# A change to a kernel

A Trainium2 kernel in raw Bass. Each change is traced through the code before it is run; then its result is given, and at the end why.

## The inputs

From the reference program:

~~~python
kernel_name = 'mk_decoder_postln_d1_seqx_r2_e2dfc6'
~~~

The reference program's inputs, by name, type and shape:

~~~text
x: float32 [2, 2048, 512]
ctx_1024: float32 [2, 77, 512]
mask_Bx1x1xS2_ff0: float32 [2, 1, 1, 77]
L0_attn_Wqkv: float32 [1536, 512]
L0_attn_Wout: float32 [512, 512]
L0_attn_bout: float32 [512]
L0_xattn_Wq: float32 [512, 512]
L0_xattn_bq: float32 [512]
L0_xattn_Wk: float32 [512, 512]
L0_xattn_bk: float32 [512]
L0_xattn_Wv: float32 [512, 512]
L0_xattn_bv: float32 [512]
L0_xattn_Wo: float32 [512, 512]
L0_xattn_bo: float32 [512]
L0_ffn_w1: float32 [8, 512, 256]
L0_ffn_b1: float32 [8, 256]
L0_ffn_w2: float32 [8, 256, 512]
L0_ffn_b2: float32 [8, 512]
L0_ffn_centroids: float32 [8, 512]
L0_ffn_w_route: float32 [8, 512]
~~~

## The kernel

This version passes the check below. Parts that the changes do not touch are left out, as marked.

~~~python
from contextlib import ExitStack
import concourse.bass as bass
from concourse import mybir
F32, F16, BF16 = mybir.dt.float32, mybir.dt.float16, mybir.dt.bfloat16
ALU, ACT, AX = mybir.AluOpType, mybir.ActivationFunctionType, mybir.AxisListType
B, T, D, H, DH = 2, 2048, 512, 16, 32
S2 = 77
E, DE = 8, 256
N = B * T
P = 128
KT = D // P
HG = P // DH
NG = H // HG
CH = 512
NC = N // CH
CPB = T // CH
TT = CH // P
FT = E * DE // P
EPS = 1e-5
NEG = -1e9
XS = 32.0
WS = 512.0
UN = 1.0 / (XS * WS)
# ... lines 24 to 28 left out
        self.sem, self.per = stack.enter_context(nc.semaphore(name)), per
    def lead(self, engine, made=0):
        engine.sem_inc(self.sem, self.per - made)
    def at(self, lap, k):
        return (lap + 1) * self.per + k + 1
def sems(nc, stack, name, n):
    return [stack.enter_context(nc.semaphore(f"{name}{s}")) for s in range(n)]
# ... lines 36 to 41 left out
def project(nc, S, xT, wqkvT, ctxT, wk, wv, woutT, wq, wo, w1, w2, centroids, routeT, smalls, bk, bv,
# ... lines 43 to 45 left out
    NB, NQ, NV, NU = 8, 4, 2, 2
    RAWS = 2
    KVC = B * S2
    half = lambda t: t.rearrange("p t n -> p (t n)")
# ... lines 50 to 55 left out
    NP = len(pieces)
# ... lines 57 to 60 left out
    ITEMS = []
# ... lines 62 to 69 left out
        who = "act" if ITEMS[n][0] == "key" else "dve"
        return who, sum(("act" if kind == "key" else "dve") == who for kind, _, _ in ITEMS[:n + 1])
    with ExitStack() as stack:
        sb = lambda *a: stack.enter_context(nc.sbuf_tensor(*a))
        sem = lambda name: stack.enter_context(nc.semaphore(name))
# ... lines 75 to 93 left out
        w_loaded = sems(nc, stack, "w_loaded", 3)
# ... lines 95 to 102 left out
        prod_ready, hi_ready, dve_took, act_took = (sem(n) for n in (
            "prod_ready", "hi_ready", "dve_took", "act_took"))
        piece_hi, piece_lo = sem("piece_hi"), sem("piece_lo")
        consts, cleared, squared, norm_ready, cent_ready, route_ready = (sem(n) for n in (
            "consts", "cleared", "squared", "norm_ready", "cent_ready", "route_ready"))
# ... lines 108 to 297 left out
                    nc.vector.tensor_scalar(S["route_p"][0][:], route_raw[:], WS, None,
                                            ALU.mult).then_inc(route_ready, 1)
                    dve.wait_ge(route_ready, 1)
                    nc.vector.scalar_tensor_tensor(S["route_p"][1][:], route_raw[:], WS, S["route_p"][0][:], ALU.mult,
                                                   ALU.subtract).then_inc(route_ready, 1)
        @block.tensor
        def _(pe):
            def product(n):
                if n >= NB:
                    who, count = taken(n - NB)
                    pe.wait_ge(act_took if who == "act" else dve_took, count)
                return prod[:, n % NB]
# ... lines 310 to 347 left out
def self_attention(nc, S, x_rows, q_parts, k_parts, v_rows, o_parts, inv_rows, first_chain):
# ... lines 349 to 361 left out
    NKU, NVU, NAUX = len(KU), len(VU), len(AUX)
    POOLED = [[n for n, (k, kt) in enumerate(KU) if k == c and (kt >= c * TT or kt % 3 != 2)]
              for c in range(CPB)]
    ADDS = [n for tiles in POOLED for n in tiles[1:]]
    NP = 5
    RING = 3
# ... lines 368 to 405 left out
        lead = 0.0
# ... lines 407 to 458 left out
    with ExitStack() as stack:
        sb = lambda *a: stack.enter_context(nc.sbuf_tensor(*a))
# ... lines 461 to 488 left out
        made, const_ready, factors_ready = (stack.enter_context(nc.semaphore(s)) for s in
# ... lines 490 to 501 left out
        added = Count(nc, stack, "added", 2 * len(ADDS))
# ... lines 503 to 569 left out
        def _(sp):
            def load(g, a, c):
                b, f = g // NG, (g % NG) * P
                cols = bass.ds(b * T + c * CH, CH)
# ... lines 574 to 582 left out
            def turn(i, n):
# ... lines 584 to 588 left out
            def step(i, s, first, end):
# ... lines 590 to 626 left out
            chain, _ = first_chain["work"]["sp"](sp)
# ... lines 628 to 641 left out
        def _(act):
# ... lines 643 to 647 left out
            def upper(i, n):
                k = n // NAUX * CPB + AUX[n % NAUX][1]
                slot = n % (2 * NAUX) % RING
# ... lines 651 to 654 left out
            def step(i, s, first, end):
# ... lines 656 to 688 left out
            chain, begin, _ = first_chain["work"]["act"](act)
# ... lines 690 to 695 left out
        def _(dve):
            for count in (s_read, max_ready, recips):
                count.lead(dve)
            def aux(i, n):
                what, c, unit = AUX[n % NAUX]
                slot = n % (2 * NAUX) % RING
# ... lines 702 to 722 left out
            def step(i, s, first, end):
# ... lines 724 to 731 left out
            chain, begin, _ = first_chain["work"]["dve"](dve)
# ... lines 733 to 738 left out
        def _(pe):
            for count in (st_ready, pv_done, den_ready, s_ready):
                count.lead(pe)
            def aux(i, n):
                what, c, unit = AUX[n % NAUX]
                k = n // NAUX * CPB + c
                slot, a = n % (2 * NAUX) % RING, k // CPB % 2
# ... lines 746 to 758 left out
            def scores(i, p):
                c, kt, h = VU[p % NVU]
                a, slot = p // NVU % 2, p % (2 * NVU) % RING
# ... lines 762 to 767 left out
                last = nc.tensor.matmul(st_ps[:, slot, off:], k_pair[a][:, h, kt * P:(kt + 1) * P],
                                        q_pair[a][:, c, h, off:], start=True, stop=not diagonal)
                if diagonal:
                    last = nc.tensor.matmul(st_ps[:, slot, off:off + P], ident[:], future[:], start=False, stop=True)
                last.then_inc(st_ready.sem, 1)
            heads = [slice(h * DH, (h + 1) * DH) for h in range(HG)]
            def values(i, k):
# ... lines 775 to 782 left out
                for h, out in enumerate(heads):
                    last = nc.tensor.matmul(o_ps[out, off:], v_sb[a][:, kt, out], probs[:, k % NP, h, off:],
# ... lines 785 to 787 left out
            def sums(i, k):
# ... lines 789 to 796 left out
                for h, out in enumerate(heads):
                    last = nc.tensor.matmul(den_ps[out, off:], ones[:], probs[:, k % NP, h, off:], start=opens,
                                            stop=whole and k % NKU == LAST_TILE[c])
                last.then_inc(pv_done.sem, 1)
            def totals(i, c):
# ... lines 802 to 805 left out
                for h, out in enumerate(heads):
                    last = nc.tensor.matmul(den_ps[out, :], ones[:], total[:, c % 2, h], start=opens, stop=True)
                last.then_inc(den_ready.sem, 1)
            def step(i, s, first, end):
# ... lines 810 to 829 left out
                    aux(i, n)
                for piece in first_at("pe", s, end):
                    chain(-1, 1, *piece)
            chain, begin, _ = first_chain["work"]["pe"](pe)
            begin()
            pe.wait_ge(const_ready, 2)
            for n in range(AHEAD):
                aux(0, n)
            pe.wait_ge(factors_ready, 2)
# ... lines 839 to 872 stand in the diff
    LOOPED = (NC - 2) // 2
    SECOND = STAGES.index("out2")
    VALUE = ("probs0", "probs1", "pv0", "probs2", "pv1", "probs3", "pv2", "pv3")
    value_at = [(89 + n, stage) for n, stage in enumerate(VALUE)]
    first_chain = {
        "sp": [(-40, "load"), (31, "turn")],
        "pool": [(-100, "rows"), (12, "out"), (62, "scores1"), (68, "scores2"), (74, "scores3")] + value_at,
        "act": [(24 + j, "turn1", j) for j in range(TT)] + [(39 + 3 * o, "query", o) for o in range(KT)]
        + [(59, "scores0"), (65, "scores1"), (69, "scores2"), (73, "scores3")] + value_at,
        "dve": [(-2, "out"), (14, "norm1"), (24, "turn1"), (52, "scores0"), (58, "scores1"), (64, "scores2"),
# ... lines 883 to 886 left out
    W = dict(S)
    x1, oT, soft = (W[k] for k in ("x1", "oT", "soft"))
# ... lines 889 to 895 left out
    def nth(uses, k):
        return uses[:k].count(uses[k])
    with ExitStack() as stack:
        sb = lambda *a: stack.enter_context(nc.sbuf_tensor(*a))
        keys = W["kv"][:, 0:NG * KS].rearrange("p (g n) -> p g n", g=NG)
        vals = W["kv"][0:S2, NG * KS:NG * KS + D]
        mask_sb = W["kv"][:, NG * KS + D:NG * KS + D + S2]
        stats, agg, rstd = sb("stats", [P, TT, 6], F32), sb("agg", [P, TT, 2], F32), sb("rstd", [P, TT], F32)
        smax, ssum = sb("smax", [P, TT, H], F32), sb("ssum", [P, TT, H], F32)
        def count(name, per):
            return Count(nc, stack, name, 2 * per)
        def sem(name):
# ... lines 908 to 914 stand in the diff
        hi_ready = count("hi_ready", TT + NG + TT)
        lo_ready = count("lo_ready", 2 * TT)
        turn_done = sem("turn_done")
        biased = count("biased", 2 * TT)
        summed, spread, varied = count("summed", 2 * TT), count("spread", 2 * TT), count("varied", 2)
        rooted = count("rooted", 2)
        normed = count("normed", 2 * TT)
        masked = count("masked", 1)
        smaxed, shifted, exped = count("smaxed", TT), count("shifted", TT), count("exped", TT)
        ssummed, inverted, probs_ready = count("ssummed", TT), count("inverted", TT), count("probs_ready", TT)
# ... lines 925 to 930 stand in the diff
        h_hi, h_lo = count("h_hi", 2 * E), count("h_lo", 2 * E)
        added = count("acc_added", TT * (E + 1))
        summed3, spread3, varied3 = count("summed3", TT), count("spread3", TT), count("varied3", 1)
        rooted3, normed3 = count("rooted3", 1), count("normed3", TT)
        def at(c, i, u, k):
            return c.at(i, u * (c.per // 2) + k)
        def chunk(i, u):
            return 2 * i + u + 1
        def chain_slot(i, u, k):
            return ((2 * i + u) * NUSE + k) % CB
        def chain_out(i, u, k):
            if in_first(i, u, k):
                return first_chain["banks"][:, k % FCB]
            return cps[:, chain_slot(i, u, k)]
        def in_first(i, u, k):
            return 2 * i + u < 0 and k < AT_O
        def experts_slot(i, u, f):
            return ((2 * i + u) * NUNIT + f) % FB
        def parity(u):
# ... lines 950 to 968 stand in the diff
            slot(LOOPED, 0)
            slot(LOOPED, 1, with_chain=False)
        def lead(engine, chain_counts, expert_counts):
            for c in chain_counts:
                c.lead(engine, made=c.per // 2)
            for c in expert_counts:
                c.lead(engine)
        def context_loader(engine):
            def load_context(n):
                b = n // CPB
                engine.dma_start(W["kv"][:, 0:NG * KS], k_blocks[bass.ds(b, 1)].rearrange(
                    "b p n -> (b p) n")).then_inc(kv_loaded, 16)
                engine.dma_start(vals, v_ctx[bass.ds(b, 1)].rearrange("b p n -> (b p) n")).then_inc(kv_loaded, 16)
                engine.dma_start(mask_sb, mask[bass.ds(b, 1)].rearrange("b a c s -> (b a c s)").partition_broadcast(
                    P)).then_inc(kv_loaded, 16)
            return load_context
        def turned_at(n, which):
            return 16 * TT * (2 * n + which + 1)
        def sp_work(sp):
            load_context = context_loader(sp)
            def turn(i, u, which):
                dst = x2T[parity(u)] if which else x1T
                for j in range(TT):
                    sp.wait_ge(lo_ready.sem, at(lo_ready, i, u, which * TT + j))
                    sp.dma_start(dst[:, :, :, j * P:(j + 1) * P].rearrange("p s t n -> p (s t) n"),
                                 row_parts[:, j].rearrange("p s n -> p (s n)"),
                                 transpose=True).then_inc(turn_done, 16)
            def store(i, u):
                sp.wait_ge(normed3.sem, at(normed3, i, u, TT - 1))
                sp.dma_start(out[bass.ds((chunk(i, u) - 1) * CH, CH), :].rearrange("(j p) d -> p j d", p=P),
                             x2[u][:]).then_inc(stored[u], 16)
            def first(what):
                if what == "load":
                    load_context(0)
                else:
# ... lines 1004 to 1010 stand in the diff
                        turn(i, u, 1)
                        store(i, u)
                turn(LOOPED, 0, 0)
                turn(LOOPED, 0, 1)
                store(LOOPED, 0)
                store(LOOPED, 1)
                for s in stored:
                    sp.wait_ge(s, stored_at(NC // 2))
            return first, rest
        def pool_work(pool):
            def begin():
                lead(pool, (biased, rooted, probs_ready, norm_rooted), (rooted3,))
            def add_row(row, j):
                nc.gpsimd.tensor_tensor(x1[:, j], x1[:, j], row[:], ALU.add).then_inc(biased.sem, 1)
# ... lines 1025 to 1030 left out
            def chain(i, u, stage):
# ... lines 1032 to 1036 left out
                elif stage.startswith("scores"):
                    at_end = int(stage[-1])
                    for j in ([at_end - 1] if at_end else []) + ([at_end] if at_end == TT - 1 else []):
                        pool.wait_ge(inverted.sem, at(inverted, i, u, j))
                        nc.gpsimd.tensor_tensor(soft[:, j], soft[:, j], ssum[:, j, :].rearrange(
                            "p (h a) -> p h a", a=1).broadcast_to([P, H, S2]), ALU.mult).then_inc(probs_ready.sem, 1)
                elif stage.startswith("pv"):
                    g = int(stage[-1])
                    pool.wait_ge(c_ready.sem, at(c_ready, i, u, AT_VAL[g]))
# ... lines 1046 to 1052 left out
                elif stage == "route":
                    pool.wait_ge(square_held.sem, at(square_held, i, u, 0))
                    nc.gpsimd.tensor_tensor(rnorm[:], square[:], power[:, 0:TT], ALU.pow).then_inc(norm_rooted.sem, 1)
            def finish(i, u):
                pool.wait_ge(varied3.sem, at(varied3, i, u, 0))
                root(rstd3[:], rooted3, TT)
            def rest():
                nc.gpsimd.memset(g_stack[:], 0.0).then_inc(zeroed, 1)
                nc.gpsimd.memset(b2_stack[:], 0.0).then_inc(zeroed, 1)
                run(pool, program(chain, finish=finish))
            return chain, begin, rest
# ... lines 1064 to 1070 stand in the diff
            def chain(i, u, stage, only=None):
                parts = range(TT) if only is None else [only]
                p = parity(u)
                if stage in ("turn1", "turn2"):
                    src, done = (x1, 0) if stage == "turn1" else (x2[p], TT)
                    for j in parts:
# ... lines 1077 to 1083 stand in the diff
                elif stage == "query":
                    for o in parts:
                        bank = wait_product(i, u, AT_Q + o)
                        nc.scalar.activation(xq[:, o], bank, ACT.Identity, bias=W["bq_sb"][:, o:o + 1],
                                             scale=UN).then_inc(act_read.sem, 1)
                elif stage.startswith("scores"):
                    j = int(stage[-1])
                    act.wait_ge(shifted.sem, at(shifted, i, u, j))
                    nc.scalar.activation(soft[:, j], soft[:, j], ACT.Exp).then_inc(exped.sem, 1)
                elif stage.startswith("probs"):
                    g = int(stage[-1])
                    for h in range(HG):
                        bank = wait_product(i, u, AT_TURN[g] + h)
                        nc.scalar.activation(turned(g)[:, h], bank[0:S2], ACT.Copy).then_inc(act_read.sem, 1)
                elif stage.startswith("pv"):
                    g = int(stage[-1])
                    bank = wait_product(i, u, AT_VAL[g])
                    nc.scalar.activation(oT[:, 0, g], bank, ACT.Copy, scale=XS).then_inc(hi_ready.sem, 1)
                elif stage == "route":
                    for j in range(TT):
                        act.wait_ge(normed.sem, at(normed, i, u, TT + j))
# ... lines 1105 to 1113 stand in the diff
                    act.wait_ge(f_ready.sem, at(f_ready, i, u, f))
                    act.wait_ge(h_lo.sem, at(h_lo, i, u, n - 2))
                    nc.scalar.activation(hidden[:, n % 2], fps[:, experts_slot(i, u, f)], ACT.Gelu,
                                         bias=W["b1_sb"][:, n:n + 1], scale=UN).then_inc(gelu_done.sem, 1)
                    act.wait_ge(gelu_done.sem, at(gelu_done, i, u, n))
                    if j == 0:
                        act.wait_ge(f_ready.sem, at(f_ready, i, u, UNITS.index(("expert", e - 2, TT - 1)) if e >= 2
# ... lines 1121 to 1126 stand in the diff
                    nc.scalar.activation(gT[:], fps[0:GS, experts_slot(i, u, f)].rearrange("e (j n) -> e j n", j=TT),
                                         ACT.Copy).then_inc(gate_read.sem, 1)
            def split_b2():
                act.wait_ge(zeroed, 2)
                act.wait_ge(b2_loaded, 48)
# ... lines 1132 to 1149 stand in the diff
            def lo_part(i, u, k, hi_index, dst, hi):
                bank = chain_out(i, u, k)
                dve.wait_ge(hi_ready.sem, at(hi_ready, i, u, hi_index))
                nc.vector.scalar_tensor_tensor(dst, bank, XS, hi, ALU.mult, ALU.subtract).then_inc(dve_read.sem, 1)
            def rows_lo(i, u, src, which, hi_index):
                for j in range(TT):
                    dve.wait_ge(hi_ready.sem, at(hi_ready, i, u, hi_index + j))
                    nc.vector.scalar_tensor_tensor(row_parts[:, j, 1], src[:, j], XS, row_parts[:, j, 0], ALU.mult,
                                                   ALU.subtract).then_inc(lo_ready.sem, 1)
            def spreads(rows, st, ag, rs, c, i, u, which, source, k0):
                c_sum, c_spread, c_var, _, _ = c
                for j in range(TT):
# ... lines 1162 to 1164 left out
                    nc.vector.bn_stats(st[:, j], rows[:, j]).then_inc(c_sum.sem, 1)
# ... lines 1166 to 1198 left out
            def chain(i, u, stage):
# ... lines 1200 to 1211 left out
                elif stage.startswith("scores"):
                    j = int(stage[-1])
                    if j == 0:
                        dve.wait_ge(kv_loaded, 48 * (chunk(i, u) + 1))
                        nc.vector.tensor_scalar(mask_sb, mask_sb, NEG, None, ALU.mult).then_inc(masked.sem, 1)
# ... lines 1217 to 1225 left out
                elif stage == "out2":
                    dve.wait_ge(stored[p], stored_at(i + u))
                    for j in range(TT):
                        dve.wait_ge(biased.sem, at(biased, i, u, TT + j))
                        bank = wait_product(i, u, AT_O + j)
                        nc.vector.scalar_tensor_tensor(x2[p][:, j], bank, UN, x1[:, j], ALU.mult,
                                                       ALU.add).then_inc(dve_read.sem, 1)
                    spreads(x2[p], stats, agg, rstd, chain_norm, i, u, 1, dve_read, nth(USES, AT_O))
                elif stage == "norm2":
                    norm(x2[p], agg, rstd, chain_norm, i, u, 1)
                elif stage == "turn2":
                    rows_lo(i, u, x2[p], 1, TT + NG)
# ... lines 1238 to 1292 stand in the diff
                    dve.wait_ge(gelu_done.sem, at(gelu_done, i, u, n))
# ... lines 1294 to 1306 stand in the diff
                c = summed3, spread3, varied3, rooted3, normed3
                spreads(x2[u], stats3, agg3, rstd3, c, i, u, 0, added, E * TT)
                norm(x2[u], agg3, rstd3, c, i, u, 0)
            def rest():
                dve.wait_ge(zeroed, 2)
                dve.wait_ge(b2_split, 3)
                nc.vector.scalar_tensor_tensor(b2_stack[2 * GP:2 * GP + E], b2_sb[2 * GP:2 * GP + E], WS,
                                               b2_hi[2 * GP:2 * GP + E], ALU.mult, ALU.subtract).then_inc(b2_ready, 1)
                run(dve, program(chain, experts, finish))
            return chain, begin, rest
        def pe_work(pe):
            def begin():
                lead(pe, (c_ready,), (f_ready,))
            def chain_bank(i, u, k):
                if in_first(i, u, k) and k < FCB:
                    pe.wait_ge(*first_chain["banks_free"])
                    return chain_out(i, u, k)
                back = FCB if in_first(i, u, k) else CB
                if k >= back:
                    who = USES[k - back]
                    c, n = (act_read if who == "act" else dve_read), nth(USES, k - back)
                else:
                    who = USES[NUSE + k - CB]
                    c = act_read if who == "act" else dve_read
                    n = nth(USES, NUSE + k - CB) - c.per // 2
                pe.wait_ge(c.sem, at(c, i, u, n))
# ... lines 1333 to 1339 stand in the diff
            def product(bank, lhs, rhs, tiles):
                steps = [(t, a, b) for t in range(tiles) for a, b in TERMS]
                for n, (t, a, b) in enumerate(steps):
                    last = nc.tensor.matmul(bank, lhs(a, t), rhs(b, t), start=(n == 0), stop=(n == len(steps) - 1))
                return last
            def chain(i, u, stage, only=None):
                parts = range(TT) if only is None else [only]
                p = parity(u)
                if stage in ("out", "out2"):
                    if stage == "out":
                        pe.wait_ge(oT_loaded, 16 * (chunk(i, u) + 1))
                        k0, w = AT_OUT, W["wout_p"]
                    else:
                        pe.wait_ge(dve_read.sem, at(dve_read, i, u, nth(USES, AT_O - 1)))
                        k0, w = AT_O, W["wo_p"]
                    for j in parts:
                        bank = chain_bank(i, u, k0 + j)
                        product(bank, lambda a, t: oT[:, a, t, j * P:(j + 1) * P], lambda b, t: w[b][:, t],
                                KT).then_inc(c_ready.sem, 1)
                elif stage == "query":
                    pe.wait_ge(turn_done, turned_at(chunk(i, u), 0))
# ... lines 1361 to 1364 left out
                elif stage.startswith("scores"):
                    j = int(stage[-1])
                    if j == 0:
                        pe.wait_ge(kv_loaded, 48 * (chunk(i, u) + 1))
                        pe.wait_ge(act_read.sem, at(act_read, i, u, KT - 1))
                    for g in range(NG):
                        bank = chain_bank(i, u, AT_S + j * NG + g)
                        nc.tensor.matmul(bank[:, 0:KS], xq[:, g, j * P:(j + 1) * P], keys[:, g], start=True,
                                         stop=True).then_inc(c_ready.sem, 1)
                elif stage.startswith("probs"):
                    g = int(stage[-1])
                    pe.wait_ge(probs_ready.sem, at(probs_ready, i, u, TT - 1))
                    for h in range(HG):
                        bank = chain_bank(i, u, AT_TURN[g] + h)
                        for j in range(TT):
                            last = nc.tensor.transpose(bank[0:S2, j * P:(j + 1) * P], soft[:, j, g * HG + h], ident[:])
                        last.then_inc(c_ready.sem, 1)
                elif stage.startswith("pv"):
                    g = int(stage[-1])
                    bank = chain_bank(i, u, AT_VAL[g])
                    pe.wait_ge(act_read.sem, at(act_read, i, u, nth(USES, AT_TURN[g] + HG - 1)))
                    for h in range(HG):
                        f = (g * HG + h) * DH
# ... lines 1388 to 1422 stand in the diff
        for name, shape in (("w1_p", [P, KT, E * DE]), ("w2_p", [P, FT, D])):
            W[name] = [sb(f"{name}_{s}", shape, F16) for s in ("hi", "lo")]
        x2, x2T = ([sb(f"{name}_{a}", shape, dt) for a in range(2)]
                   for name, shape, dt in (("x2", [P, TT, D], F32), ("x2T", [P, 2, KT, CH], F16)))
        hidden, hT = sb("hidden", [P, 2, CH], F32), sb("hT", [P, 2, 2, 2, CH], F16)
        stats3, agg3, rstd3 = sb("stats3", [P, TT, 6], F32), sb("agg3", [P, TT, 2], F32), sb("rstd3", [P, TT], F32)
        square, rnorm = sb("square", [P, TT], F32), sb("rnorm", [P, TT], F32)
        logit, weight = sb("logit", [P, TT, E], F32), sb("weight", [P, TT, E], F32)
        top, chosen, gsum = sb("top", [P, TT, 8], F32), sb("chosen", [P, TT, E], F32), sb("gsum", [P, TT], F32)
        gates = sb("gates", [P, TT, E], F32)
        gates_un = [sb(f"gates_un{a}", [P, TT, E], F32) for a in range(2)]
        g_hi = sb("g_hi", [P, TT, E], F16)
        g_stack, gT = sb("g_stack", [P, TT, GS], F32), sb("gT", [GS, TT, P], F16)
        b2_sb, b2_hi, b2_stack = sb("b2_sb", [GS, D], F32), sb("b2_hi", [GS, D], F16), sb("b2_stack", [GS, D], F16)
# ... lines 1437 to 1445 stand in the diff
            sp_work(sp)[-1]()
        @block.gpsimd
        def _(pool):
            pool_work(pool)[-1]()
        @block.scalar
        def _(act):
            act_work(act)[-1]()
        @block.vector
        def _(dve):
            dve_work(dve)[-1]()
        @block.tensor
        def _(pe):
            pe_work(pe)[-1]()
def layer(nc, x_rows, xT, ctxT, mask, wqkvT, woutT, bout, wq, bq, wk, bk, wv, bv, wo, bo, w1, b1, w2, b2, centroids,
          routeT, out):
    dram = lambda name, shape, dt: nc.dram_tensor(name, shape, dt).ap()
    q_parts, k_parts, o_parts = (dram(n, [2, D, N], F16) for n in ("q_parts", "k_parts", "o_parts"))
    v_rows = dram("v_rows", [N, D], F32)
    inv_rows = dram("inv_rows", [2, HG, CH], F32)
    w_parts = dram("w_parts", [2 * KT, P, 2, KT * D], F16)
    k_blocks, v_ctx = dram("k_blocks", [B, P, NG * HG * S2], F32), dram("v_ctx", [B, S2, D], F32)
    with ExitStack() as stack:
        S = lasting(nc, stack)
# ... lines 1469 to 1475 left out
def lasting(nc, stack):
    S = {}
    for name, shape, dt in (("x1", [P, TT, D], F32), ("oT", [P, 2, KT, CH], F16), ("ident", [P, P], F32),
# ... lines 1479 to 1481 left out
        S[name] = stack.enter_context(nc.sbuf_tensor("keep_" + name, shape, dt))
    for name, shape in (("wout_p", [P, KT, D]), ("wq_p", [P, KT, D]), ("wo_p", [P, KT, D]),
                        ("route_p", [P, KT, 2 * E])):
        S[name] = [stack.enter_context(nc.sbuf_tensor(f"{name}_{s}", shape, F16)) for s in ("hi", "lo")]
    for name in ("x_loaded", "oT_loaded"):
        S[name] = stack.enter_context(nc.semaphore("half_" + name))
# ... lines 1488 to 1512 left out
~~~

## The check

Each version is built for the chip and then run in the instruction-level simulator with its race detector on. The run must end, and the outputs must be finite and agree with the reference within bounds. A version can fail by a data race, a semaphore race, a deadlock, NaN or inf, wrong values, a read of memory that it has not written, or a refusal by the build. The simulator fills memory that was never written with NaN and refuses most reads of bytes that still belong to an earlier tile.

## Change 1, to the kernel above

~~~diff
--- before.py
+++ after.py
@@ -839,34 +839,33 @@
             laps(pe, step)
 def load_rows(sp, S, x_rows, o_parts, n):
     rows = bass.ds(n * CH, CH)
+    sp.dma_start(S["oT"][:], o_parts[:, :, rows].rearrange("s (t p) n -> p s t n", p=P)).then_inc(S["oT_loaded"], 16)
     sp.dma_start(S["x1"][:], x_rows[rows, :].rearrange("(j p) d -> p j d", p=P)).then_inc(S["x_loaded"], 16)
-    sp.dma_start(S["oT"][:], o_parts[:, :, rows].rearrange("s (t p) n -> p s t n", p=P)).then_inc(S["oT_loaded"], 16)
 def chains(nc, S, attention, x_rows, o_parts, mask, w_parts, k_blocks, v_ctx, b2, out):
     KS = HG * S2
     SCALE = DH ** -0.5
     USES = (["dve"] * TT + ["act"] * KT + ["dve"] * (TT * NG)
-            + ["act"] * HG + (["act"] * HG + ["dve"]) * (NG - 1) + ["dve"] + ["dve"] * TT
-            + ["dve"])
+            + ["act"] * HG + (["act"] * HG + ["dve"]) * (NG - 1) + ["dve"] + ["dve"] * TT)
     AT_OUT, AT_Q = 0, TT
     AT_S = AT_Q + KT
     AT_PV = AT_S + TT * NG
     AT_O = AT_PV + (HG + 1) * NG
     AT_TURN = [AT_PV + max(g * (HG + 1) - 1, 0) for g in range(NG)]
     AT_VAL = [AT_TURN[g + 1] + HG for g in range(NG - 1)] + [AT_O - 1]
-    AT_R = AT_O + TT
     NUSE, CB, FB, FCB = len(USES), 4, 4, 3
     GP = 32
     GS = 3 * GP
-    UNITS = []
+    UNITS = [("route", 0, 0)]
     for e in range(E + 1):
-        UNITS += [("hidden", e, n) for n in range(2) if e < E] + [("gate", 0, 0)] * (e == 0)
-        UNITS += [("bias", 0, j) for j in range(TT) if e == 1] + [("expert", e - 1, j) for j in range(TT) if e > 0]
+        UNITS += [("hidden", e, n) for n in range(2) if e < E] + [("expert", e - 1, j) for j in range(TT) if e > 0]
+        UNITS += [("gate", 0, 0)] * (e == 1) + [("bias", 0, j) for j in range(TT) if e == 1]
     NUNIT = len(UNITS)
-    F_USES = [{"hidden": "act", "gate": "turn"}.get(kind, "dve") for kind, _, _ in UNITS]
+    F_USES = [{"hidden": "act", "gate": "turn", "route": "route"}.get(kind, "dve") for kind, _, _ in UNITS]
     GATE, LAST_BIAS = UNITS.index(("gate", 0, 0)), UNITS.index(("bias", 0, TT - 1))
-    PLAN = [("out", 1), ("norm1", 1), ("turn1", 7), ("query", 1), ("scores0", 2), ("scores1", 7), ("scores2", 6),
+    UNITS_FIRST = 3
+    PLAN = [("out", 2), ("norm1", 1), ("turn1", 13), ("query", 1), ("scores0", 2), ("scores1", 7), ("scores2", 6),
             ("scores3", 6), ("probs0", 0), ("probs1", 1), ("pv0", 1), ("probs2", 0), ("pv1", 1), ("probs3", 0),
-            ("pv2", 3), ("pv3", 1), ("out2", 4), ("norm2", 2), ("turn2", 5), ("route", 4), ("gate", 0)]
+            ("pv2", 3), ("pv3", 1), ("out2", 4), ("norm2", 1), ("turn2", 4), ("route", 0)]
     STAGES, FILL = zip(*PLAN)
     assert sum(FILL) == NUNIT
     FROM = [sum(FILL[:n]) for n in range(len(FILL))]
@@ -908,7 +907,7 @@
             return stack.enter_context(nc.semaphore(name))
         x_loaded, oT_loaded, kv_loaded = S["x_loaded"], S["oT_loaded"], sem("kv_loaded")
         stored = sems(nc, stack, "stored", 2)
-        w_loaded = sem("expert_w_loaded")
+        w1_loaded, w2_loaded = sem("w1_loaded"), sems(nc, stack, "w2_loaded", 2)
         c_ready = count("c_ready", NUSE)
         act_read = count("act_read", USES.count("act"))
         dve_read = count("dve_read", USES.count("dve"))
@@ -925,6 +924,7 @@
         squared, square_held, norm_rooted = count("squared", TT), count("square_held", 1), count("norm_rooted", 1)
         routed = count("routed", 16)
         gate_exped, gated, gate_read = count("gate_exped", 1), count("gated", 1), count("gate_read", 1)
+        route_read = count("route_read", 1)
         zeroed, b2_loaded, b2_split, b2_ready = sem("zeroed"), sem("b2_loaded"), sem("b2_split"), sem("b2_ready")
         f_ready = count("f_ready", NUNIT)
         gelu_done = count("gelu_done", 2 * E)
@@ -950,19 +950,21 @@
             return 1 - u
         def program(chain, experts=None, finish=None):
             def slot(i, u, with_chain=True, with_experts=True, start=0):
+                ahead = UNITS_FIRST if (i, u) == (0, 0) else 0
+                if with_experts and experts:
+                    for f in range(ahead):
+                        experts(i, u, f, *UNITS[f])
                 for n, stage in enumerate(STAGES):
                     if with_chain and n >= start:
                         chain(i, u, stage)
                     if with_experts and experts:
-                        for f in range(FROM[n], FROM[n] + FILL[n]):
+                        for f in range(max(FROM[n], ahead), FROM[n] + FILL[n]):
                             experts(i, u, f, *UNITS[f])
                 if with_experts and finish:
                     finish(i, u)
             return slot
-        def run(engine, slot, weights_used=False):
+        def run(engine, slot):
             slot(-1, 1, with_experts=False, start=SECOND)
-            if weights_used:
-                engine.wait_ge(w_loaded, 16 * len(weights))
             for i in range(LOOPED):
                 slot(i, 0)
                 slot(i, 1)
@@ -1004,7 +1006,17 @@
                     turn(-1, 1, 0)
             def rest():
                 start_stored(sp, stored)
+                for r in range(3):
+                    sp.dma_start(b2_sb[r * GP:r * GP + E], b2).then_inc(b2_loaded, 16)
+                for dst, src in weights[0]:
+                    sp.dma_start(dst, src).then_inc(w1_loaded, 16)
                 turn(-1, 1, 1)
+                sp.wait_ge(turn_done, turned_at(0, 1))
+                load_rows(sp, S, x_rows, o_parts, 1)
+                load_context(1)
+                for part, loaded in zip(weights[1:], w2_loaded):
+                    for dst, src in part:
+                        sp.dma_start(dst, src).then_inc(loaded, 16)
                 for i in range(LOOPED):
                     for u in range(2):
                         turn(i, u, 0)
@@ -1064,7 +1076,7 @@
         def act_work(act):
             load_context = context_loader(act)
             def begin():
-                lead(act, (act_read, hi_ready, exped, squared, gate_exped), (gelu_done, gate_read, h_hi))
+                lead(act, (act_read, hi_ready, exped, squared), (gelu_done, gate_exped, gate_read, h_hi))
             def wait_product(i, u, k):
                 act.wait_ge(c_ready.sem, at(c_ready, i, u, k))
                 return chain_out(i, u, k)
@@ -1077,7 +1089,7 @@
                         act.wait_ge(normed.sem, at(normed, i, u, done + j))
                         nc.scalar.activation(row_parts[:, j, 0], src[:, j], ACT.Copy,
                                              scale=XS).then_inc(hi_ready.sem, 1)
-                elif stage == "norm2" and chunk(i, u) + 1 < NC:
+                elif stage == "norm2" and 0 < chunk(i, u) < NC - 1:
                     act.wait_ge(dve_read.sem, at(dve_read, i, u, nth(USES, AT_O + TT - 1)))
                     load_rows(act, S, x_rows, o_parts, chunk(i, u) + 1)
                     load_context(chunk(i, u) + 1)
@@ -1105,9 +1117,6 @@
                         nc.scalar.activation(soft[:].rearrange("p j h s -> p (j h s)")[:, j * D:(j + 1) * D],
                                              x2[p][:, j], ACT.Square,
                                              accum_out=square[:, j:j + 1]).then_inc(squared.sem, 1)
-                elif stage == "gate":
-                    act.wait_ge(routed.sem, at(routed, i, u, 8))
-                    nc.scalar.activation(weight[:], logit[:], ACT.Exp).then_inc(gate_exped.sem, 1)
             def experts(i, u, f, kind, e, j):
                 if kind == "hidden":
                     n = 2 * e + j
@@ -1121,6 +1130,9 @@
                                                     else UNITS.index(("expert", E + e - 2, TT - 1)) - NUNIT))
                     nc.scalar.activation(hT[:, 0, e % 2, j], hidden[:, n % 2], ACT.Copy,
                                          scale=XS).then_inc(h_hi.sem, 1)
+                    if (e, j) == (0, 1):
+                        act.wait_ge(routed.sem, at(routed, i, u, 8))
+                        nc.scalar.activation(weight[:], logit[:], ACT.Exp).then_inc(gate_exped.sem, 1)
                 elif kind == "gate":
                     act.wait_ge(f_ready.sem, at(f_ready, i, u, f))
                     act.wait_ge(f_ready.sem, at(f_ready, i, u, LAST_BIAS - NUNIT))
@@ -1132,18 +1144,13 @@
                 for r, dst in ((0, b2_stack), (GP, b2_stack), (2 * GP, b2_hi)):
                     nc.scalar.activation(dst[r:r + E], b2_sb[r:r + E], ACT.Copy, scale=WS).then_inc(b2_split, 1)
             def rest():
-                for r in range(3):
-                    act.dma_start(b2_sb[r * GP:r * GP + E], b2).then_inc(b2_loaded, 16)
-                for dst, src in weights:
-                    act.dma_start(dst, src).then_inc(w_loaded, 16)
                 split_b2()
                 run(act, program(chain, experts))
             return chain, begin, rest
         def dve_work(dve):
             def begin():
                 lead(dve, (dve_read, lo_ready, summed, spread, varied, normed, masked, smaxed, shifted, ssummed, inverted,
-                       square_held, routed), (h_lo, added, summed3, spread3, varied3, normed3))
-                gated.lead(dve, made=1)
+                       square_held), (h_lo, added, routed, route_read, gated, summed3, spread3, varied3, normed3))
             def wait_product(i, u, k):
                 dve.wait_ge(c_ready.sem, at(c_ready, i, u, k))
                 return chain_out(i, u, k)
@@ -1238,55 +1245,60 @@
                 elif stage == "route":
                     dve.wait_ge(squared.sem, at(squared, i, u, TT - 1))
                     nc.vector.tensor_scalar(square[:], square[:], 1e-24, None, ALU.max).then_inc(square_held.sem, 1)
-                    dve.wait_ge(norm_rooted.sem, at(norm_rooted, i, u, 0))
-                    bank = wait_product(i, u, AT_R)[:, 0:TT * 2 * E].rearrange("p (j n) -> p j n", j=TT)
-                    wide = lambda a: a.rearrange("p (j a) -> p j a", a=1).broadcast_to([P, TT, E])
-                    nc.vector.scalar_tensor_tensor(weight[:], bank[:, :, 0:E], UN, wide(rnorm[:]), ALU.mult,
-                                                   ALU.mult).then_inc(routed.sem, 1)
-                    dve.wait_ge(routed.sem, at(routed, i, u, 0))
-                    half = TT // 2
-                    nc.vector.scalar_tensor_tensor(logit[:, 0:half], bank[:, 0:half, E:2 * E], UN, weight[:, 0:half],
-                                                   ALU.mult, ALU.add).then_inc(routed.sem, 1)
-                    dve.wait_ge(routed.sem, at(routed, i, u, 1))
-                    nc.vector.scalar_tensor_tensor(logit[:, half:], bank[:, half:, E:2 * E], UN, weight[:, half:],
-                                                   ALU.mult, ALU.add).then_inc(dve_read.sem, 1)
-                    for r, step in ((0, 4), (half, 7)):
-                        for j in range(r, r + half):
-                            nc.vector.max(top[:, j], logit[:, j]).then_inc(routed.sem, 1)
-                        dve.wait_ge(dve_read.sem, at(dve_read, i, u, nth(USES, AT_R)))
-                        dve.wait_ge(routed.sem, at(routed, i, u, step - 1))
-                        nc.vector.tensor_tensor(chosen[:, r:r + half], logit[:, r:r + half],
-                                                top[:, r:r + half, 1:2].broadcast_to([P, half, E]),
-                                                ALU.is_ge).then_inc(routed.sem, 1)
-                    dve.wait_ge(routed.sem, at(routed, i, u, 7))
-                    nc.vector.tensor_tensor(logit[:], logit[:], top[:, :, 0:1].broadcast_to([P, TT, E]),
-                                            ALU.subtract).then_inc(routed.sem, 1)
-                elif stage == "gate":
-                    dve.wait_ge(gate_exped.sem, at(gate_exped, i, u, 0))
-                    nc.vector.tensor_tensor(weight[:], weight[:], chosen[:], ALU.mult).then_inc(routed.sem, 1)
-                    dve.wait_ge(routed.sem, at(routed, i, u, 9))
-                    nc.vector.reduce_sum(gsum[:], weight[:], AX.X).then_inc(routed.sem, 1)
-                    dve.wait_ge(routed.sem, at(routed, i, u, 10))
-                    nc.vector.reciprocal(gsum[:], gsum[:]).then_inc(routed.sem, 1)
-                    dve.wait_ge(routed.sem, at(routed, i, u, 11))
-                    wide = gsum[:].rearrange("p (j a) -> p j a", a=1).broadcast_to([P, TT, E])
-                    nc.vector.scalar_tensor_tensor(gates[:], weight[:], XS, wide, ALU.mult,
-                                                   ALU.mult).then_inc(routed.sem, 1)
-                    dve.wait_ge(routed.sem, at(routed, i, u, 12))
-                    nc.vector.tensor_copy(g_hi[:], gates[:]).then_inc(routed.sem, 1)
-                    dve.wait_ge(routed.sem, at(routed, i, u, 13))
-                    dve.wait_ge(f_ready.sem, at(f_ready, i, u, GATE))
-                    parts = g_stack[:].rearrange("p j (a e) -> p j a e", a=3)
-                    nc.vector.tensor_copy(parts[:, :, 0:3:2, 0:E], g_hi[:].rearrange("p j (a e) -> p j a e", a=1)
-                                          .broadcast_to([P, TT, 2, E])).then_inc(routed.sem, 1)
-                    nc.vector.tensor_tensor(g_stack[:, :, GP:GP + E], gates[:], g_hi[:],
-                                            ALU.subtract).then_inc(routed.sem, 1)
-                    nc.vector.scalar_tensor_tensor(gates_un[p][:], weight[:], UN, wide, ALU.mult,
-                                                   ALU.mult).then_inc(gated.sem, 1)
+            def route(i, u, f):
+                dve.wait_ge(norm_rooted.sem, at(norm_rooted, i, u, 0 - norm_rooted.per // 2))
+                dve.wait_ge(f_ready.sem, at(f_ready, i, u, f))
+                bank = fps[:, experts_slot(i, u, f)][:, 0:TT * 2 * E].rearrange("p (j n) -> p j n", j=TT)
+                wide = lambda a: a.rearrange("p (j a) -> p j a", a=1).broadcast_to([P, TT, E])
+                nc.vector.scalar_tensor_tensor(weight[:], bank[:, :, 0:E], UN, wide(rnorm[:]), ALU.mult,
+                                               ALU.mult).then_inc(routed.sem, 1)
+                dve.wait_ge(routed.sem, at(routed, i, u, 0))
+                half = TT // 2
+                nc.vector.scalar_tensor_tensor(logit[:, 0:half], bank[:, 0:half, E:2 * E], UN, weight[:, 0:half],
+                                               ALU.mult, ALU.add).then_inc(routed.sem, 1)
+                dve.wait_ge(routed.sem, at(routed, i, u, 1))
+                nc.vector.scalar_tensor_tensor(logit[:, half:], bank[:, half:, E:2 * E], UN, weight[:, half:],
+                                               ALU.mult, ALU.add).then_inc(route_read.sem, 1)
+                for r, step in ((0, 4), (half, 7)):
+                    for j in range(r, r + half):
+                        nc.vector.max(top[:, j], logit[:, j]).then_inc(routed.sem, 1)
+                    dve.wait_ge(route_read.sem, at(route_read, i, u, 0))
+                    dve.wait_ge(routed.sem, at(routed, i, u, step - 1))
+                    nc.vector.tensor_tensor(chosen[:, r:r + half], logit[:, r:r + half],
+                                            top[:, r:r + half, 1:2].broadcast_to([P, half, E]),
+                                            ALU.is_ge).then_inc(routed.sem, 1)
+                dve.wait_ge(routed.sem, at(routed, i, u, 7))
+                nc.vector.tensor_tensor(logit[:], logit[:], top[:, :, 0:1].broadcast_to([P, TT, E]),
+                                        ALU.subtract).then_inc(routed.sem, 1)
+            def gate(i, u):
+                dve.wait_ge(gate_exped.sem, at(gate_exped, i, u, 0))
+                nc.vector.tensor_tensor(weight[:], weight[:], chosen[:], ALU.mult).then_inc(routed.sem, 1)
+                dve.wait_ge(routed.sem, at(routed, i, u, 9))
+                nc.vector.reduce_sum(gsum[:], weight[:], AX.X).then_inc(routed.sem, 1)
+                dve.wait_ge(routed.sem, at(routed, i, u, 10))
+                nc.vector.reciprocal(gsum[:], gsum[:]).then_inc(routed.sem, 1)
+                dve.wait_ge(routed.sem, at(routed, i, u, 11))
+                wide = gsum[:].rearrange("p (j a) -> p j a", a=1).broadcast_to([P, TT, E])
+                nc.vector.scalar_tensor_tensor(gates[:], weight[:], XS, wide, ALU.mult,
+                                               ALU.mult).then_inc(routed.sem, 1)
+                dve.wait_ge(routed.sem, at(routed, i, u, 12))
+                nc.vector.tensor_copy(g_hi[:], gates[:]).then_inc(routed.sem, 1)
+                dve.wait_ge(routed.sem, at(routed, i, u, 13))
+                dve.wait_ge(f_ready.sem, at(f_ready, i, u, GATE - NUNIT))
+                parts = g_stack[:].rearrange("p j (a e) -> p j a e", a=3)
+                nc.vector.tensor_copy(parts[:, :, 0:3:2, 0:E], g_hi[:].rearrange("p j (a e) -> p j a e", a=1)
+                                      .broadcast_to([P, TT, 2, E])).then_inc(routed.sem, 1)
+                nc.vector.tensor_tensor(g_stack[:, :, GP:GP + E], gates[:], g_hi[:],
+                                        ALU.subtract).then_inc(routed.sem, 1)
+                nc.vector.scalar_tensor_tensor(gates_un[u][:], weight[:], UN, wide, ALU.mult,
+                                               ALU.mult).then_inc(gated.sem, 1)
             def experts(i, u, f, kind, e, j):
                 bank = fps[:, experts_slot(i, u, f)]
                 q = u
                 if kind == "gate":
+                    return
+                if kind == "route":
+                    route(i, u, f)
                     return
                 if kind == "hidden":
                     n = 2 * e + j
@@ -1294,13 +1306,17 @@
                     dve.wait_ge(h_hi.sem, at(h_hi, i, u, n))
                     nc.vector.scalar_tensor_tensor(hT[:, 1, e % 2, j], hidden[:, n % 2], XS, hT[:, 0, e % 2, j],
                                                    ALU.mult, ALU.subtract).then_inc(h_lo.sem, 1)
+                    if (e, j) == (1, 0):
+                        gate(i, u)
                     return
                 dve.wait_ge(f_ready.sem, at(f_ready, i, u, f))
                 if kind == "bias":
+                    dve.wait_ge(added.sem, at(added, i, u, j))
                     nc.vector.scalar_tensor_tensor(x2[q][:, j], bank, UN, x2[q][:, j], ALU.mult,
                                                    ALU.add).then_inc(added.sem, 1)
                 else:
-                    dve.wait_ge(added.sem, at(added, i, u, e * TT + j))
+                    if e > 0:
+                        dve.wait_ge(added.sem, at(added, i, u, e * TT + j))
                     nc.vector.scalar_tensor_tensor(x2[q][:, j], bank, gates_un[q][:, j, e:e + 1], x2[q][:, j],
                                                    ALU.mult, ALU.add).then_inc(added.sem, 1)
             def finish(i, u):
@@ -1333,7 +1349,7 @@
                 return chain_out(i, u, k)
             def experts_bank(i, u, f):
                 who = F_USES[f - FB]
-                c = {"act": gelu_done, "turn": gate_read, "dve": added}[who]
+                c = {"act": gelu_done, "turn": gate_read, "route": route_read, "dve": added}[who]
                 n = nth(F_USES, (f - FB) % NUNIT) - (0 if f >= FB else c.per // 2)
                 pe.wait_ge(c.sem, at(c, i, u, n))
                 return fps[:, experts_slot(i, u, f)]
@@ -1388,35 +1404,37 @@
                         last = nc.tensor.matmul(bank[h * DH:(h + 1) * DH], vals[:, f:f + DH], turned(g)[:, h],
                                                 start=True, stop=True)
                     last.then_inc(c_ready.sem, 1)
-                elif stage == "route":
-                    pe.wait_ge(turn_done, turned_at(chunk(i, u), 1))
-                    bank = chain_bank(i, u, AT_R)
-                    for j in range(TT):
-                        last = product(bank[:, j * 2 * E:(j + 1) * 2 * E],
-                                       lambda a, t: x2T[p][:, a, t, j * P:(j + 1) * P],
-                                       lambda b, t: W["route_p"][b][:, t], KT)
-                    last.then_inc(c_ready.sem, 1)
             def experts(i, u, f, kind, e, j):
                 bank = experts_bank(i, u, f)
-                if kind == "bias":
+                if kind == "route":
+                    pe.wait_ge(turn_done, turned_at(2 * i + u, 1))
+                    for r in range(TT):
+                        last = product(bank[:, r * 2 * E:(r + 1) * 2 * E],
+                                       lambda a, t: x2T[u][:, a, t, r * P:(r + 1) * P],
+                                       lambda b, t: W["route_p"][b][:, t], KT)
+                elif kind == "bias":
                     pe.wait_ge(b2_ready, 1)
                     pe.wait_ge(gate_read.sem, at(gate_read, i, u, 0))
                     last = nc.tensor.matmul(bank, gT[:, j], b2_stack[:], start=True, stop=True)
                 elif kind == "gate":
-                    pe.wait_ge(routed.sem, at(routed, i, u, 15 - routed.per // 2))
+                    pe.wait_ge(routed.sem, at(routed, i, u, 15))
                     for r in range(TT):
                         last = nc.tensor.transpose(bank[0:GS, r * P:(r + 1) * P], g_stack[:, r], ident[:])
                 elif kind == "hidden":
                     n = 2 * e + j
+                    if (i, u, n) == (0, 0, 0):
+                        pe.wait_ge(w1_loaded, 16 * len(weights[0]))
                     last = product(bank, lambda a, t: W["w1_p"][a][:, t, n * P:(n + 1) * P],
                                    lambda b, t: x2T[u][:, b, t], KT)
                 else:
+                    if (i, u, j) == (0, 0, 0) and e % (E // 2) == 0:
+                        pe.wait_ge(w2_loaded[2 * e // E], 16 * len(weights[1 + 2 * e // E]))
                     pe.wait_ge(h_lo.sem, at(h_lo, i, u, 2 * e + 1))
                     last = product(bank, lambda a, t: hT[:, a, e % 2, t, j * P:(j + 1) * P],
                                    lambda b, t: W["w2_p"][b][:, 2 * e + t], DE // P)
                 last.then_inc(f_ready.sem, 1)
             def rest():
-                run(pe, program(chain, experts), weights_used=True)
+                run(pe, program(chain, experts))
             return chain, begin, rest
         first_chain["work"] = {"sp": sp_work, "pool": pool_work, "act": act_work, "dve": dve_work, "pe": pe_work}
         attention(first_chain)
@@ -1437,9 +1455,9 @@
         cps = stack.enter_context(nc.psum_tensor("cps", [P, CB, CH], F32))
         fps = stack.enter_context(nc.psum_tensor("fps", [P, FB, CH], F32))
         cols = lambda t: t.rearrange("p t n -> p (t n)")
-        weights = [(part[:, t], w_parts[t, :, s]) for t in range(KT) for s, part in enumerate(W["w1_p"])]
-        weights += [(cols(part[:, n * KT:(n + 1) * KT]), w_parts[KT + n, :, s])
-                    for n in range(FT // KT) for s, part in enumerate(W["w2_p"])]
+        weights = [[(part[:, t], w_parts[t, :, s]) for t in range(KT) for s, part in enumerate(W["w1_p"])]]
+        weights += [[(cols(part[:, n * KT:(n + 1) * KT]), w_parts[KT + n, :, s])
+                     for n in (a, a + 1) for s, part in enumerate(W["w2_p"])] for a in (0, 2)]
         block = stack.enter_context(nc.Block())
         @block.sync
         def _(sp):
~~~

### Trace

1. Hunks in order.
- `load_rows` swaps the order of the two DMAs (`oT`, `x1`).
- The routing product leaves the chain (`USES`, `AT_R` gone) and becomes expert unit `("route", 0, 0)` in `fps`. The gate moves after expert 0, the bias after the gate. `PLAN` is changed and `UNITS_FIRST` is new.
- `w_loaded` becomes `w1_loaded` and `w2_loaded[2]`; `route_read` is added.
- `slot` runs three units ahead for (0,0).
- SP now loads b2, the weights, and rows and context for chunk 1. ACT loads only for `0 < chunk < NC - 1`.
- The gate Exp on ACT moves behind hidden (0,1).
- DVE gains `route(i, u, f)` and `gate(i, u)`; gate runs after hidden (1,0). Leads are regrouped, and the `added` waits change.
- PE gains the route unit, and its gate wait becomes `routed` 15 of the same pass.
- `weights` becomes three lists.

2. Counts. `USES` has 4+4+16+4+15+1+4 = 48 entries, so `NUSE` is 48 and `AT_O` is 44. Units: 0 route, 1-2 hidden 0, 3-4 hidden 1, 5-8 expert 0, 9 gate, 10-13 bias, 14-15 hidden 2, 16-19 expert 1, up to 50-53 expert 7. `NUNIT` is 54. `FILL` is 2+1+13+1+2+7+6+6 = 38, then 7 over probs/pv gives 45, then 4+1+4+0 gives 54, so the assert holds. `FROM` puts f=0,1 in `out`, f=2 in `norm1` and f=3..15 in `turn1`.

3. Does bank reuse in `fps` still hold? At (0,0), f=0: `F_USES[-4]` is "dve", n = 32-36 = -4, `added.per` is 72, and the wait is 72-4+1 = 69. The lead is 72, so it passes. f=3 waits for 72. f=4 waits for `route_read` index 0, raised by the second logit half, the last read of the route bank. f=5 waits for `gelu_done` 0. At u=1 the slots shift by 54 % 4 = 2 and the previous user is still four units back. Chain banks: k<4 waits for the previous chunk's last four dve reads, the out2 reads. Closed.

4. Semaphore offsets. `norm_rooted` has per 2 and lead 1; the first slot adds 1. DVE waits at (0,0) for 2+0-1+1 = 2: right. `routed` moves to the expert group with lead 32; index 0 at (0,0) is 33. Its increments in one pass are two scaled/add ops, 2 max, chosen (4), 2 max, chosen (7), subtract (8), then 9 to 15 in gate: sixteen. `step - 1` gives 3 and 6, right. `gate_exped`, `gated` and `route_read` have full leads. `GATE - NUNIT` at (0,0) is 108+9-54+1 = 64, under the lead of 108.

5. Can the early units deadlock? At (0,0) DVE does route f=0, waiting for PE's `f_ready`; PE waits for `turn_done` 128, given by SP's `turn(-1, 1, 1)`. ACT at f=2 waits for `routed` 8, made by DVE at f=0. DVE's gate at f=3 waits for `gate_exped`, made by ACT at f=2. PE's gate at f=9 waits for `routed` 15, made by DVE at f=3. ACT and the gate-less engines fall through `route`. No cycle.

6. SP's moved loads. `sp.wait_ge(turn_done, turned_at(0, 1))` follows `lo_ready`, which follows the norm of x2, hence the out2 reads of `x1` and PE's reads of `oT`; chunk 0's scores are long past, and its pv products too, so `kv` is free. ACT loads chunk 2 onward, so each chunk is loaded once. `x_loaded` and `oT_loaded` are separate semaphores, so the swapped order changes no wait.

7. Weights. `weights[0]` is the w1 list and PE waits for its whole length before hidden 0. `weights[1]` covers n=0,1, columns 0..7, used by experts 0..3; `weights[2]` covers 8..15, used by 4..7. PE waits at e=0 and e=4 with `w2_loaded[0]` and `[1]`. Right.

8. The `x2` accumulation. Increments of `added` are now expert 0 (0-3), bias (4-7), expert 1 (8-11). Bias j waits for index j; expert 1 j waits for 4+j, the bias. Expert 0 waits for none: its `x2` was normalised before `lo_ready`, the turn, `turn_done`, PE's route and `f_ready`, and DVE waited for `squared`, so ACT's reads are over. Closed.

9. `gates_un`: who orders its write with its first read? The write is the last op of `gate`: `nc.vector.scalar_tensor_tensor(gates_un[u][:], ...).then_inc(gated.sem, 1)`, at DVE f=3, after `h_lo` 2. The read is expert 0, f=5..8: `gates_un[q][:, j, e:e + 1]`, with q = u. Between them DVE has f=4: wait `gelu_done` 3, wait `h_hi` 3, the `h_lo` 3 op. Then f=5 waits only for `f_ready` 5; `if e > 0` skips `added`, and no printed line of `experts` waits for `gated`.

10. Could one of those waits cover it transitively? PE at f=5 waits for `gelu_done` 0 and `h_lo` at 2*0+1 = 1; both precede `gate`. PE at f=4 waits for `route_read`, from f=0. PE first waits for `routed` 15 at f=9, after all four expert-0 products. ACT at f=4 waits for `f_ready` 4 and `h_lo` 1, both without the gate. No chain stage stands between f=3 and f=15. So nothing reached by expert 0's waits follows the `gated` increment.

11. Was this ordered before? The old gate stage ended the preceding slot; later DVE ops raised `h_lo` 1 for expert 0, PE waited for that, and `f_ready` brought it back to DVE. That path carried the write, and moving the gate behind `h_lo` 2 cuts it.

12. Does queue order on DVE suffice? The Trainium skill's VectorE page says the drain does not make a same-engine read-after-write safe, naming a per-partition scalar operand read stale; it also says one intervening DVE op removed that on silicon, and here `h_lo` 3 intervenes. That is a measured timing, not a semaphore order. A detector that works on semaphore order would still report the pair; the kernel itself waits on `added` and `routed` for same-engine reads. The values in the simulator would probably be right.

13. Remaining places. `g_stack` is guarded by `f_ready` of the previous gate, `gT` by `LAST_BIAS - NUNIT`, `weight` by `routed` 8 before Exp. Operand kinds are those of the removed code. These close.

14. Weighing: every other moved dependency has a closing line. The one open pair is DVE's write of `gates_un[u]` and expert 0's read of it, unordered in every slot and met first at (0,0). The forecast is a data race, with some chance that the intervening op or in-order queue is accepted as an order.

Verdict before the run: it fails with a data race (chance of passing: 27 in 100).

### Result

The version failed with a data race.

~~~text
RaceCondition: Single-core race (core 0)
READ(gates_un0) without proper synchronization with prior op WRITE(gates_un0) which is DVE instruction #2651, but this READ is only synchronized with DVE instructions through #2648.
Prior Instruction I-20819 : DVE TensorScalarPtr out=[dt.float32@gates_un0_set:[[32, 128], [1, 32]]] in=[dt.float32@weight_set:[[32, 128], [1, 32]], 0.00006103515625, dt.float32@gsum_set:[[4, 128], [1, 4], [0, 8]]] op0=AluOpType.mult reverse0=False op1=AluOpType.mult reverse1=False apply_transpose=False is_tensor_scalar_addr=False is_scalar_tensor_tensor=True is_tensor_tensor_scan=False negate_second_output=False  update:S[gated]++1
Current Instruction I-20824 : DVE TensorScalarPtr wait:S[f_ready]>=114 out=[dt.float32@x2_0_set:[[2048, 128], [1, 512]]] in=[dt.float32@fps_set+512:[[2048, 128], [1, 512]], dt.float32@gates_un0_set:[[32, 128], [1, 1]], dt.float32@x2_0_set:[[2048, 128], [1, 512]]] op0=AluOpType.mult reverse0=False op1=AluOpType.add reverse1=False apply_transpose=False is_tensor_scalar_addr=False is_scalar_tensor_tensor=True is_tensor_tensor_scan=False negate_second_output=False  update:S[acc_added]++1
~~~

## Trying a fix

Step 9 found this fault: DVE #2651 is the `gates_un0` write that raises `gated`. The reading DVE instruction, I-20824, waits for `f_ready` 114, unit 5, and is synchronized only through #2648. Expert 0 needs a wait on `gated`, placed where `added` is skipped.

~~~diff
--- before.py
+++ after.py
@@ -1318,4 +1318,6 @@
                     if e > 0:
                         dve.wait_ge(added.sem, at(added, i, u, e * TT + j))
+                    else:
+                        dve.wait_ge(gated.sem, at(gated, i, u, 0))
                     nc.vector.scalar_tensor_tensor(x2[q][:, j], bank, gates_un[q][:, j, e:e + 1], x2[q][:, j],
                                                    ALU.mult, ALU.add).then_inc(added.sem, 1)
~~~

`gated` has per 2 and a full lead of 2, so the wait at (0,0) is for 3, which this slot's gate supplies. The gate at unit 3 always precedes expert 0 at unit 5, so no deadlock follows. Later experts inherit the order through `added`. The remaining risk is a second race that this one hid, in the reordered units or SP's loads; their printed waits appear to close. Chance of passing: 86 in 100.

The patched version passed the check.

The run confirms that the `gated` wait closes the pair and that no further fault shows in the check; the patched version was not run on a chip. It cures the fault and keeps the change whole. Only the j=0 wait is needed: at j=1 to 3 it repeats a count already reached. DVE gives up starting expert 0's first add before the `gates_un` write completes.

## Why change 1 failed

The rule, from the message: a DVE read of what DVE wrote needs an explicit drain or a semaphore path that starts at the write or at a later compute op of that engine; DVE issue order alone is not one. Before the change the gate preceded `h_lo` 1, which PE awaited and `f_ready` returned to DVE.

The Trainium skill's VectorE page measures stale scalar operands between consecutive DVE ops, and says one intervening op removes that. The `h_lo` 3 op intervenes, so likely only the checker objects here; not run.

The trace in hindsight. The forecast was right. Steps 9 and 10 decided it, and both hold: they paired the `gates_un` write in unit 3 with expert 0's read in unit 5 and showed that the waits in between bypass `gated`. Step 12's doubt, whether the checker takes DVE queue order or an intervening op as enough, is settled: it does not. Its guess about right simulator values stays not run. The remark in step 6 that chunk 0's scores are past leans partly on left-out lines; the patched version's pass agrees with it.

To carry over. When a producer moves later on an engine while its same-engine consumer stays, retrace the semaphore path that used to carry the write back, here `h_lo` 1 through PE to `f_ready`, and check that it still starts at the write or at a later op of that engine.
